# A change to a kernel

A Trainium2 kernel in raw Bass. Each change is traced through the code before it is run; then its result is given, and at the end why.

## The inputs

From the reference program:

~~~python
kernel_name = 'mk_decoder_preln_d2_seqx_r8_4de48b'
~~~

The reference program's inputs, by name, type and shape:

~~~text
x: float32 [64, 64, 256]
ctx_512: float32 [64, 64, 64]
L0_attn_norm_scale: float32 [256]
L0_attn_in_proj_w: float32 [256, 1284]
L0_attn_conv_weight: float32 [4, 512]
L0_attn_conv_bias: float32 [512]
L0_attn_A_log: float32 [4]
L0_attn_dt_bias: float32 [4]
L0_attn_D: float32 [512]
L0_attn_out_proj_w: float32 [512, 256]
L0_xattn_Wq: float32 [2048, 256]
L0_xattn_w_kc_q: float32 [16, 128, 192]
L0_xattn_w_kc_kv: float32 [16, 128, 64]
L0_xattn_W_qr: float32 [16, 192, 64]
L0_xattn_W_kr: float32 [16, 64, 64]
L0_xattn_Wo: float32 [256, 2048]
L0_ffn_Wr: float32 [256, 7]
L0_ffn_br: float32 [7]
L0_ffn_gate_bias: float32 [7]
L0_ffn_Wup: float32 [7, 256, 256]
L0_ffn_bup: float32 [7, 256]
L0_ffn_Wgate: float32 [7, 256, 256]
L0_ffn_bgate: float32 [7, 256]
L0_ffn_Wdown: float32 [7, 256, 256]
L0_ffn_bdown: float32 [7, 256]
L0_ffn_Wsu: float32 [256, 256]
L0_ffn_bsu: float32 [256]
L0_ffn_Wsg: float32 [256, 256]
L0_ffn_bsg: float32 [256]
L0_ffn_Wsd: float32 [256, 256]
L0_ffn_bsd: float32 [256]
L1_attn_time_decay: float32 [256]
L1_attn_time_first: float32 [256]
L1_attn_time_mix_key: float32 [1, 1, 256]
L1_attn_time_mix_value: float32 [1, 1, 256]
L1_attn_time_mix_receptance: float32 [1, 1, 256]
L1_attn_Wk: float32 [256, 256]
L1_attn_Wv: float32 [256, 256]
L1_attn_Wr: float32 [256, 256]
L1_attn_Wo: float32 [256, 256]
L1_ffn_gate_w: float32 [64, 256]
L1_ffn_mask_up_w: float32 [8, 256, 8]
L1_ffn_gate_proj_w: float32 [8, 176, 256]
L1_ffn_up_proj_w: float32 [8, 176, 256]
L1_ffn_down_proj_w: float32 [8, 256, 176]
L1_ffn_inv_map: int32 [8, 8]
~~~

## The kernel

This version passes the check below. Parts that the changes do not touch are left out, as marked.

~~~python
from contextlib import ExitStack
import numpy as np
import concourse.bass as bass
from concourse import mybir
# ... lines 5 to 10 stand in the diff
NT = 32
TB = 2
# ... lines 13 to 18 stand in the diff
NH = 16
NEG = -1.0e38
class Call:
    def __init__(self, select, args, kwargs):
# ... lines 23 to 28 stand in the diff
    n = 1
    for d in ap.shape[1:]:
        n *= d
    return n
def pointers(args):
    return sum(not isinstance(a, (int, float)) and a is not None and len(a.shape) == 2 and a.shape[1] == 1
               for a in args)
class Lengths:
    def matmul(self, out, lhsT, rhs, **_):
        return 4 * width(rhs) / 2.4
    def transpose(self, out, in_, ident):
        return 108
    def activation(self, out, in_, func, bias=0.0, **_):
        return 70 + width(out) / 1.2 + 93 * pointers([bias])
# ... lines 43 to 60 left out
    tensor_tensor_scan = scan
class PoolLengths(Lengths):
    def tensor_tensor(self, out, in0, in1, how):
        return 150 + width(out) * (2.1 if how != ALU.pow else 250)
    def tensor_scalar(self, out, *_):
# ... lines 66 to 71 stand in the diff
LAG = {"pe": 197, "act": 150, "dve": 128, "pool": 80, "sp": 2500}
class Ins:
    def __init__(self, queue, call, after, lane, job):
        self.queue, self.call, self.after, self.lane, self.job = queue, call, after, lane, job
        self.sem, self.step, self.value, self.end, self.used = None, 1, 0, None, False
class Queue:
    def __init__(self, name, sem, lengths):
        self.name, self.sem, self.lengths = name, sem, lengths
        self.lanes, self.pending, self.lane, self.job = {}, {}, -1, 0
        self.order = []
    def wait(self, *tokens):
        self.pending.setdefault(self.lane, []).extend(x for x in tokens if x is not None)
    def put(self, call, *tokens):
        self.wait(*tokens)
        ins = Ins(self, call, self.pending.pop(self.lane, []), self.lane, self.job)
        ins.sem = self.sem
        self.lanes.setdefault(self.lane, []).append(ins)
        return ins
    def dma(self, call, sem, *tokens):
        ins = self.put(call, *tokens)
        ins.sem, ins.step, ins.used = sem, 16, True
        return ins
    @property
    def last(self):
        lane = self.lanes.get(self.lane)
        return lane[-1] if lane else None
# ... lines 98 to 107 stand in the diff
def order(queues):
    clock = {q: 0.0 for q in queues}
    heads = {(q, lane): 0 for q in queues for lane in q.lanes}
    ready = {}
    counts = {}
    table = [0]
    def other(ins):
        t = TABLES.get(ins.call.args[2], 0) if ins.queue.name == "act" else 0
        return t if t != table[0] else 0
    left = sum(len(v) for q in queues for v in q.lanes.values())
    while left:
        best = None
        for (q, lane), n in heads.items():
            ins = q.lanes[lane][n] if n < len(q.lanes[lane]) else None
            if ins is None:
                continue
            at = ready.get(ins)
            if at is None:
                at = 0.0
                for dep in ins.after:
# ... lines 128 to 134 stand in the diff
            key = (max(at, clock[q]) + (SWITCH_NS if other(ins) else 0), ins.job)
            if best is None or key < best[0]:
                best = (key, q, lane, ins)
        assert best is not None, "the lanes wait for each other"
        (start, _), q, lane, ins = best
        heads[(q, lane)] += 1
        length = ins.call.on(q.lengths)
        if other(ins):
            table[0] = other(ins)
            start += TABLE_NS - SWITCH_NS
        clock[q] = start + length
        ins.end = clock[q]
        q.order.append(ins)
        left -= 1
    for q in queues:
        for ins in q.order:
            for dep in ins.after:
                dep.used = True
    for q in queues:
        for ins in q.order:
            if ins.used:
# ... lines 156 to 162 stand in the diff
}
def build(nc, t, out):
    ctx = ExitStack()
    with ctx:
        def sb(name, n, parts=P, dt=F32):
            return ctx.enter_context(nc.sbuf_tensor(name, [parts, n], dt))
        sems = {}
        def sem(name):
            if name not in sems:
                sems[name] = ctx.enter_context(nc.semaphore(name))
            return sems[name]
        SB = {n: sb("c_" + n, w) for n, w in {**CONSTS, **PARAMS}.items()}
        X = sb("X", NT * 256)[:, :].rearrange("p (t c) -> p t c", t=NT)
        Aw = sb("Aw", 2 * 1024)[:, :].rearrange("p (k n) -> p k n", k=2)
        Bw = sb("Bw", 8 * 256)[:, :].rearrange("p (h n) -> p h n", h=8)
        BIG = sb("BIG", 12448)
# ... lines 179 to 186 stand in the diff
        banks = [ctx.enter_context(nc.psum_tensor(f"ps{i}", [P, 512], F32)) for i in range(8)]
        def program():
            T = Queue("pe", sem("s_pe"), Lengths())
            V = Queue("dve", sem("s_dve"), Lengths())
            A = Queue("act", sem("s_act"), Lengths())
            G = Queue("pool", sem("s_pool"), PoolLengths())
            S = Queue("sp", sem("s_sp"), Lengths())
            queues = (T, V, A, G, S)
            ident = SB["ident"][:, :]
            loads = {}
            def load(name, dst, src, wait=()):
                s = sem("l_" + name)
                S.wait(*wait)
                loads[name] = S.dma(op(lambda e: e.dma_start, dst, src), s)
            for name in ("ident", "w_in", "nscale"):
                load(name, SB[name][:, :], t[name])
            xsem = []
            def load_x(n):
                xsem.append(S.dma(op(lambda e: e.dma_start, X[:, 4 * n:4 * n + 4, :],
                    t["x"][512 * n:512 * n + 512, :].rearrange("(t p) c -> p t c", p=P)),
                      sem(f"l_x{n}")))
            load_x(0)
            for name in ("convw", "convb", "dskip", "alog", "dtb", "tri", "gt", "w_out"):
                load(name, SB[name][:, :], t[name])
# ... lines 211 to 217 stand in the diff
            moe_b = BIG[:, 12288:12320].rearrange("p (a e k) -> p a e k", a=2, e=8)
            moe_r = BIG[:, 12320:12334].rearrange("p (k n) -> p k n", k=2)
            WG = BIG[:, 0:5632].rearrange("p (k n) -> p k n", k=2)
            WD = BIG[:, 5632:8448].rearrange("p (k n) -> p k n", k=11)
            MG = BIG[0:64, 8448:11264]
            MW = BIG[:, 11264:11392].rearrange("p (k n) -> p k n", k=2)
            GW = BIG[:, 11392:11520].rearrange("p (k n) -> p k n", k=2)
            PM = BIG[0:64, 11520:11584]
# ... lines 226 to 229 left out
            mix = SB["mix"][:, :].rearrange("p (m k) -> p m k", m=3)
            omx = om[:, :].rearrange("p (m k) -> p m k", m=3)
            td65v = td65[:, :].rearrange("p (k b s) -> p k b s", k=2, b=NB)
            tdf = SB["tdf"]
            def mm(out_ap, lhsT, rhs, start, stop):
                return op(lambda e: e.matmul, out_ap, lhsT, rhs, start=start, stop=stop, skip_group_check=True)
            half = V.put(op(lambda e: e.memset, mhalf[:, :], -0.5))
            win_ok = []
            V.wait(loads["w_in"], loads["nscale"])
            for k in range(2):
                win_ok.append(V.put(op(lambda e: e.tensor_scalar, w_in[:, k, :], w_in[:, k, :],
                    SB["nscale"][:, k:k + 1], None, ALU.mult)))
            win_ok = win_ok[-1]
            ea = A.put(op(lambda e: e.activation, acst[:, 0:4], SB["alog"][:, :], ACT.Exp), loads["alog"])
            a_ok = V.put(op(lambda e: e.tensor_scalar, acst[:, 4:8], acst[:, 0:4], -1.0, None, ALU.mult), ea)
            jobs = [0]
            class Thread:
                def __init__(self, i):
                    self.i, self.done, self.at = i, [], 0
# ... lines 249 to 254 stand in the diff
                    T.wait(self.free[b])
                    return b, banks[b]
                def start(self, blk=None, rank=0):
                    jobs[0] += 1
                    for q in queues:
                        q.lane, q.job = self.i, jobs[0]
                    self.ao = self.so = 0
                    for q in (V, G, S):
                        q.wait(*self.done)
                    if blk is not None:
                        for q in (V, G):
                            q.wait(*xdone.get(blk, ()))
                def cut(self, n, parts=P):
                    self.ao += n
                    assert self.ao <= ARENA, self.ao
                    return arenas[self.i][0:parts, self.ao - n:self.ao]
                def sm(self, n):
                    self.so += n
                    assert self.so <= SMALL, self.so
                    return stores[self.i][:, self.so - n:self.so]
                def end(self, blk=None):
                    self.done = [q.last for q in (T, V, A, G)]
                    if blk is not None:
                        xdone[blk] = list(self.done)
                    for q in queues:
                        q.lane, q.job = -1, 0
            xdone = {}
            threads = [Thread(i) for i in range(NTH)]
            def norm(th, blk, hview, rms=None):
                st = th.sm(12).rearrange("p (t c) -> p t c", t=TB)
                mv = th.sm(4).rearrange("p (t c) -> p t c", t=TB)
                w = th.sm(16).rearrange("p (a t) -> p a t", t=TB)
                V.wait(xsem[blk * TB // 4])
# ... lines 288 to 298 left out
                V.wait(g)
# ... lines 300 to 308 left out
            def turned(th, h, ready, dst):
                b, ps = th.bank()
                T.wait(loads["ident"])
                for k in range(2):
                    for i in range(TB):
                        tok = T.put(op(lambda e: e.transpose, ps[:, k * 256 + i * P:k * 256 + i * P + P],
                    h[:, i, k * P:k * P + P], ident), ready)
                th.free[b] = c = A.put(op(lambda e: e.activation, dst, ps[:, :].rearrange("p (k n) -> p k n", k=2)
                    if len(dst.shape) == 3 else
                    ps[:, :].rearrange("p (k b s) -> p k b s", k=2, b=NB),
                    ACT.Copy), tok)
                return c
            def stage1(th, blk):
                th.start(blk)
                t0 = blk * TB
                hl = th.cut(512).rearrange("p (t c) -> p t c", t=TB)
                h = th.cut(512).rearrange("p (t c) -> p t c", t=TB)
                hT = th.cut(512).rearrange("p (k n) -> p k n", k=2)
# ... lines 327 to 329 left out
                hn = norm(th, blk, lambda i, x: [(hl[:, i, :], x)], lambda i: h[:, i, :])
                xa = G.put(op(lambda e: e.tensor_tensor, X[:, t0:t0 + TB, :], X[:, t0:t0 + TB, :], hl[:, :, :], ALU.add), hn)
                ht = turned(th, h, hn, hT[:, :, :])
                dz = th.sm(64).rearrange("p (a c) -> p a c", a=8)
                b, ps = th.bank()
                T.wait(ht, win_ok)
# ... lines 336 to 344 left out
                v2 = V.put(op(lambda e: e.tensor_scalar, dz[:, 4, :], dz[:, 0, :], 0.0, None, ALU.max))
# ... lines 346 to 352 left out
                V.wait(loads["convw"], loads["convb"])
                for g in range(2):
# ... lines 355 to 360 left out
                    for f in range(2):
                        ff = 2 * g + f
                        src = ps[:, f * 256:f * 256 + 256]
# ... lines 364 to 389 left out
                T.wait(loads["tri"])
                for i in range(TB):
# ... lines 392 to 394 left out
                    E = cv[:, 2 * i:2 * i + 2, :].rearrange("p a (b n) -> p (a b) n", b=2)
# ... lines 396 to 399 left out
                    A.wait(xa)
                    th.free[b] = xt_ok = A.put(op(lambda e: e.activation,
                    xt[:, :, :], ps[:, :].rearrange("p (f n) -> p f n", f=4), ACT.Copy), tok)
                    G.wait(dt_ok, loads["gt"], bc_mm)
                    for f in range(4):
                        gh = G.put(op(lambda e: e.tensor_scalar, Gh[:, f, :], SB["gt"][:, :],
                                      dz[:, 6, 4 * i + f:4 * i + f + 1], 1.0, ALU.mult, ALU.mult))
                    b, ps2 = th.bank()
                    cb = T.put(mm(ps2[:, 0:P], BC[:, 0, ts], BC[:, 1, ts], True, True), bc_ok)
                    th.free[b] = cm = V.put(op(lambda e: e.tensor_tensor, cbm, ps2[:, 0:P], SB["tri"][:, :], ALU.mult),
                                            cb, loads["tri"])
# ... lines 411 to 422 left out
                    V.wait(loads["dskip"])
# ... lines 424 to 434 left out
            def products(th, hf):
# ... lines 436 to 446 left out
                for name, dst, src in (("wqr", wqr, t["wqr"][:, hs, :]), ("wkr", wkr, t["wkr"][:, hs, :]),
                                       ("wkcq", wkcq, t["wkcq"][:, :, hs, :]), ("wq", wq, t["wq"][:, hs, :]),
                                       ("wkc", wkc, t["wkc"][:, hs, :]), ("wo", wo, t["wo"][:, hs, :])):
                    L[name] = S.dma(op(lambda e: e.dma_start, dst, src), sem(f"l_{name}{hf}"))
# ... lines 451 to 496 left out
            def stage2(th, blk):
                th.start(blk)
                t0 = blk * TB
# ... lines 500 to 507 left out
                hT = pt_[:, 512:1024].rearrange("p (k n) -> p k n", k=2)
# ... lines 509 to 511 left out
                hn = norm(th, blk, lambda i, x: [(h[:, i, :], x)])
                cosb = SB["cos"][:, :].unsqueeze(1).broadcast_to([P, NB, 64])
                r1 = G.put(op(lambda e: e.tensor_tensor, R1[:, :, :], CT[:, :, :], cosb, ALU.mult), ct, loads["cos"], loads["sin"])
# ... lines 515 to 522 left out
                ht = turned(th, h, hn, hT[:, :, :])
# ... lines 524 to 528 left out
                T.wait(*pre_done)
# ... lines 530 to 539 left out
                for i in range(TB):
                    mxs = th.sm(16)
                    sms = th.sm(16)
                    for g in range(2):
# ... lines 544 to 549 left out
                        dst = Pm[:, 4 * g:4 * g + 4, :].rearrange("p h (e l) -> p (h e) l", e=2)
                        V.wait(pv_read)
# ... lines 552 to 555 left out
                    dst, dst, sms[:, 8 * g:8 * g + 8].unsqueeze(2).broadcast_to([P, 8, 64]), ALU.mult), v)
# ... lines 557 to 559 left out
                        A.wait(pv_read)
# ... lines 561 to 572 left out
                    th.free[b] = V.put(op(lambda e: e.tensor_tensor, X[:, t0 + i, :], ps[:, 0:256], X[:, t0 + i, :],
                    ALU.add), tok)
                th.end(blk)
            def load_moe():
                w = ()
                load("moe_r", moe_r, t["moe_r"], w)
                load("moe_b", moe_b, t["moe_b"], w)
                load("bdn", bdn[:, :], t["bdn"], w)
# ... lines 581 to 596 stand in the diff
                        tok = T.put(mm(ps[:, 8 * i:8 * i + 7], hT[:, k, i * P:i * P + P], moe_r[:, k, :],
                                       k == 0, k == 1), ht, loads["moe_r"])
                r = lambda n: th.sm(TB * n).rearrange("p (t n) -> p t n", t=TB)
                gl, W, W2, t8, ms, t2, gm, pr, mx, sm = (r(7), r(13), r(13), r(8), r(7), r(7), r(7), r(8), r(1), r(1))
                z = G.put(op(lambda e: e.memset, W[:, :, 7:13], 3.0e38))
                z = G.put(op(lambda e: e.memset, pr[:, :, 7:8], 1.0))
                bc = lambda n: SB[n][:, :].unsqueeze(1).broadcast_to([P, TB, 7])
                th.free[b] = v = V.put(op(lambda e: e.tensor_tensor,
                    gl[:, :, :], ps[:, 0:16].rearrange("p (t n) -> p t n", t=TB)[:, :, 0:7], bc("rb"), ALU.add),
                    tok, loads["rb"], loads["gb"])
                v = V.put(op(lambda e: e.tensor_tensor, W[:, :, 0:7], gl[:, :, :], bc("gb"), ALU.add), v, z)
                for i in range(TB):
# ... lines 609 to 614 stand in the diff
                v = V.put(op(lambda e: e.tensor_reduce, mx[:, :, 0], gm[:, :, :], AX, ALU.max), v)
                v = V.put(op(lambda e: e.tensor_tensor, gm[:, :, :], gm[:, :, :], mx[:, :, :].broadcast_to([P, TB, 7]),
                    ALU.subtract), v)
                a = A.put(op(lambda e: e.activation, gm[:, :, :], gm[:, :, :], ACT.Exp), v)
                v = V.put(op(lambda e: e.tensor_reduce, sm[:, :, 0], gm[:, :, :], AX, ALU.add), a)
# ... lines 620 to 688 stand in the diff
                t0 = blk * TB
                h = th.cut(512).rearrange("p (t c) -> p t c", t=TB)
                pad = lambda: th.cut(2 * NB * 65)
                flat = {}
                def p4(n):
# ... lines 694 to 696 left out
                H = p4("H")
                mx = [f4() for _ in range(3)]
                K, MX, E1, E2, GV = (p4(n) for n in ("K", "MX", "E1", "E2", "GV"))
                Vv = f4()
                C = mx[1]
# ... lines 702 to 707 stand in the diff
                for m in range(3):
                    for k in range(2):
                        g = G.put(op(lambda e: e.tensor_scalar, mx[m][:, k, :, :], H[:, k, :, 0:64], omx[:, m, k:k + 1], 1.0,
                                     ALU.mult, ALU.mult), ht, om_ok)
                        mok = V.put(op(lambda e: e.scalar_tensor_tensor, mx[m][:, k, :, :], H[:, k, :, 1:65],
                    mix[:, m, k:k + 1], mx[m][:, k, :, :],
                    ALU.mult, ALU.add), g)
# ... lines 715 to 719 left out
                    src = ps[:, :].rearrange("p (k b s) -> p k b s", k=2, b=NB)
# ... lines 721 to 729 left out
                pv, cu = slice(0, 64), slice(1, 65)
# ... lines 731 to 739 left out
                V.wait(vok)
# ... lines 741 to 775 left out
            def stage5(th, blk):
                th.start(blk)
                t0 = blk * TB
# ... lines 779 to 792 left out
                mk = SB["mk"][:, :].unsqueeze(2).broadcast_to([P, 8, 64])
                G.wait(loads["mk"], loads["mv"])
# ... lines 795 to 802 left out
                hn = norm(th, blk, views)
# ... lines 804 to 815 left out
                for i in range(TB):
                    mxs = th.sm(32).rearrange("p (g k) -> p g k", g=4)
                    sms = th.sm(32).rearrange("p (g k) -> p g k", g=4)
                    def scores(g):
                        b, ps = th.bank()
                        tok = T.put(mm(ps[:, :], QB[:, i, g, :], BK[:, i, :, :], True, True), qb, bk)
                        V.wait(tr[g % 2])
# ... lines 823 to 827 left out
                    for g in range(4):
# ... lines 829 to 834 left out
                        A.wait(ptr[g % 2])
# ... lines 836 to 853 left out
            def load_ffn():
                w = tuple(moe_last)
                load("WG", WG, t["wg"].rearrange("p (k n) -> p k n", k=2), w)
                load("MW", MW, t["mw"].rearrange("p (k n) -> p k n", k=2), w)
                load("GW", GW, t["gw"].rearrange("p (k n) -> p k n", k=2), w)
                load("WD", WD, t["wd"].rearrange("p (k n) -> p k n", k=11), w)
            def prep_ffn(th):
# ... lines 861 to 866 left out
                pm = V.put(op(lambda e: e.tensor_scalar, PM, f[:, 3, :], SB["eid"][0:64, 0:1], None, ALU.is_equal),
                           v, loads["eid"], *moe_last)
# ... lines 869 to 879 left out
            def stage6(th, blk):
                th.start(blk)
                t0 = blk * TB
                h = th.cut(512).rearrange("p (t c) -> p t c", t=TB)
                hT = th.cut(512).rearrange("p (k n) -> p k n", k=2)
                r = lambda n: th.cut(TB * n).rearrange("p (t n) -> p t n", t=TB)
                sc, we, t8 = r(64), r(64), r(8)
                mx = th.sm(32)
# ... lines 888 to 894 left out
                hn = norm(th, blk, lambda i, x: [(h[:, i, :], x)])
                ht = turned(th, h, hn, hT[:, :, :])
# ... lines 897 to 915 left out
                T.wait(*ffn_ok)
# ... lines 917 to 939 left out
                for i in range(TB):
                    ts = slice(i * P, i * P + P)
                    for g in range(8):
# ... lines 943 to 948 left out
                        V.wait(agr)
# ... lines 950 to 970 left out
            s_out = sem("s_out")
            om_ok = V.put(op(lambda e: e.tensor_scalar, om[:, :], SB["mix"][:, :], -1.0, 1.0, ALU.mult, ALU.add),
                          loads["mix"])
            tdn, tfn = acst[:, 16:18], SB["tdf"][:, 2:4]
            a = A.put(op(lambda e: e.activation, acst[:, 12:14], SB["tdf"][:, 0:2], ACT.Exp), loads["tdf"])
            v = V.put(op(lambda e: e.tensor_scalar, tdn, acst[:, 12:14], -1.0, None, ALU.mult), a)
            z = G.put(op(lambda e: e.memset, td65[:, :], 0.0))
            for k in range(2):
                v = V.put(op(lambda e: e.tensor_scalar, td65v[:, k, :, 1:65], td65v[:, k, :, 1:65], tdn[:, k:k + 1],
# ... lines 980 to 994 stand in the diff
        @block.vector
        def _(eng):
            V.play(eng)
        @block.scalar
        def _(eng):
            A.play(eng)
# ... lines 1001 to 1024 stand in the diff
    f = np.float32
    inv = (f(1.0) / np.power(f(10000.0), np.arange(0, 64, 2, dtype=f) / f(64))).astype(f)
    fr = np.arange(64, dtype=f)[:, None] * inv[None, :]
    s, c = np.repeat(np.sin(fr), 2, axis=-1).astype(f), np.repeat(np.cos(fr), 2, axis=-1).astype(f)
    s[:, :32] = -s[:, :32]
    col = np.arange(64)
    return {
        "ident": np.eye(128, dtype=f),
        "tri": (same & (i[:, None] <= i[None, :])).astype(f),
        "gt": (same & (i[:, None] > i[None, :])).astype(f),
        "cos": np.ascontiguousarray(np.concatenate([c, c])), "sin": np.ascontiguousarray(np.concatenate([s, s])),
        "mv": ((i[:, None] // 64) == ((col[None, :] // 8) % 2)).astype(f),
# ... lines 1037 to 1042 stand in the diff
    from concourse.bass_utils import run_bass_kernel_spmd
    a = {k: np.asarray(v) for k, v in inputs.items()}
    def ks(w, k=2):
        n = w.shape[-1]
        return w.reshape(k, 128, n).transpose(1, 0, 2).reshape(128, k * n)
    def rep(v):
        return np.broadcast_to(v.reshape(1, -1), (128, v.size))
# ... lines 1050 to 1070 left out
    up = np.concatenate([L0("ffn_Wup"), L0("ffn_Wsu")[None]])
# ... lines 1072 to 1103 left out
~~~

## The check

Each version is built for the chip and then run in the instruction-level simulator with its race detector on. The run must end, and the outputs must be finite and agree with the reference within bounds. A version can fail by a data race, a semaphore race, a deadlock, NaN or inf, wrong values, a read of memory that it has not written, or a refusal by the build. The simulator fills memory that was never written with NaN and refuses most reads of bytes that still belong to an earlier tile. The race detector takes semaphore waits and drains, with what follows from them, as order. Queue order serves between TensorE's matmuls and transposes, except in the row-tile case below; on another engine it does not order a compute instruction's write after an earlier compute instruction's read, whatever the distance. It also counts as data races, when nothing orders them, two engines on one PSUM bank and 32-partition quadrant, reads included; two matmuls from different row tiles of one tiling mode into one bank and quadrant; and two Pool instructions in which different Q7 cores both read or both write the same 16 partitions, the cores being counted from each operand's start partition. A wait on an engine's compute instruction covers its earlier compute instructions. Most reads of SBUF or PSUM bytes last written under another tensor's name are refused, padding included.

## Change 1, to the kernel above

~~~diff
--- before.py
+++ after.py
@@ -5,6 +5,8 @@
 ALU = mybir.AluOpType
 ACT = mybir.ActivationFunctionType
 F32 = mybir.dt.float32
+U32 = mybir.dt.uint32
+NJ = 70
 I32 = mybir.dt.int32
 AX = mybir.AxisListType.X
 P = 128
@@ -13,6 +15,7 @@
 NB = 4
 NBLK = NT // TB
 NTH = 3
+LATER1, LATER2 = 8, 3
 ARENA = 5680
 SMALL = 400
 LANE_BANKS = [(0, 1, 2), (3, 4, 5), (6, 7)]
@@ -23,6 +26,11 @@
         self.select, self.args, self.kwargs = select, args, kwargs
     def on(self, eng):
         return self.select(eng)(*self.args, **self.kwargs)
+class Made(Call):
+    def __init__(self, fn, ns):
+        self.fn, self.ns, self.args = fn, ns, (None, None, None)
+    def on(self, eng):
+        return self.ns if isinstance(eng, Lengths) else self.fn(eng)
 def op(select, *args, **kwargs):
     return Call(select, args, kwargs)
 def width(ap):
@@ -66,6 +74,8 @@
         return 150 + width(out) * 1.5
     def memset(self, out, _):
         return 40 + width(out) * 0.85
+    def indirect_dma_start(self, *_):
+        return 1000
 TABLES = {ACT.Exp: 1, ACT.Silu: 2, ACT.Ln: 3}
 TABLE_NS = 1283
 SWITCH_NS = 1283
@@ -98,10 +108,13 @@
     def play(self, eng):
         seen = {}
         for ins in self.order:
+            last = {}
             for dep in ins.after:
                 if seen.get(id(dep.sem), 0) < dep.value:
                     seen[id(dep.sem)] = dep.value
-                    eng.wait_ge(dep.sem, dep.value)
+                    last[id(dep.sem)] = dep.sem
+            for key, sem in last.items():
+                eng.wait_ge(sem, seen[key])
             done = ins.call.on(eng)
             if ins.used:
                 done.then_inc(ins.sem, ins.step)
@@ -128,7 +141,7 @@
                     if dep.end is None:
                         at = None
                         break
-                    at = max(at, dep.end + LAG[dep.queue.name] + (60 if q.name == "pe" else 0))
+                    at = max(at, dep.end + (LAG["sp"] if dep.step == 16 else LAG[dep.queue.name]) + (60 if q.name == "pe" else 0))
                 if at is None:
                     continue
                 ready[ins] = at
@@ -156,7 +169,8 @@
                 counts[id(ins.sem)] = counts.get(id(ins.sem), 0) + ins.step
                 ins.value = counts[id(ins.sem)]
     return max(clock.values())
-CONSTS = {"ident": 128, "tri": 128, "gt": 128, "cos": 64, "sin": 64, "mv": 64, "mk": 8, "mg": 8, "eid": 1}
+CONSTS = {"ident": 128, "tri": 128, "gt": 128, "cos": 64, "sin": 64, "mv": 64, "mk": 8, "mg": 8, "eid": 1,
+          "lt": 128, "one": 128, "jj": 70}
 PARAMS = {
     "w_in": 2 * 1284, "nscale": 2, "convw": 16, "convb": 4, "dskip": 4, "alog": 4, "dtb": 4, "w_out": 4 * 256,
     "rb": 7, "gb": 7, "mix": 6, "tdf": 4, "w_kvro": 8 * 256,
@@ -179,8 +193,17 @@
         acst = sb("acst", 64)
         mhalf = sb("mhalf", 8)
         td65 = sb("td65", 2 * NB * 65)
+        zrow = sb("zrow", 256)
         om = sb("om", 6)
         invt = sb("invt", 64, 64, I32)
+        MS = sb("MS", 224)[:, :].rearrange("p (e t) -> p e t", e=7)
+        PR = sb("PR", 224)[:, :].rearrange("p (e t) -> p e t", e=7)
+        pAB = sb("pAB", 64)[:, :].rearrange("p (a t) -> p a t", a=2)
+        posi = sb("posi", 64, P, U32)[:, :].rearrange("p (a t) -> p a t", a=2)
+        tei = sb("tei", 2 * NJ, P, I32)[:, :].rearrange("p (a t) -> p a t", a=2)
+        hd = nc.dram_tensor("rows_by_token", (NT * P, 256), F32).ap()
+        hs_d = nc.dram_tensor("rows_by_slot", (NJ * P, 256), F32).ap()
+        ys_d = nc.dram_tensor("results_by_slot", (NJ * P, 256), F32).ap()
         bdn = sb("bdn", 256, 8)
         arenas = [sb(f"arena{i}", ARENA) for i in range(NTH)]
         stores = [sb(f"small{i}", SMALL) for i in range(NTH)]
@@ -211,7 +234,7 @@
             load_x(1)
             for n in range(2, 8):
                 load_x(n)
-            for name in ("cos", "sin", "mv", "mk", "mg", "eid", "rb", "gb", "mix", "tdf", "w_kvro"):
+            for name in ("cos", "sin", "lt", "one", "jj", "mv", "mk", "mg", "eid", "rb", "gb", "mix", "tdf", "w_kvro"):
                 load(name, SB[name][:, :], t[name])
             load("invt", invt[:, :], t["invt"])
             UP, UG, UD = (BIG[:, 4096 * n:4096 * n + 4096].rearrange("p (e k n) -> p e k n", e=8, k=2) for n in range(3))
@@ -249,6 +272,8 @@
                     self.banks = LANE_BANKS[i]
                     self.free = {b: None for b in self.banks}
                     self.csem = sem(f"s_ctx{i}")
+                    self.esem = (sem(f"s_ea{i}"), sem(f"s_eb{i}"))
+                    self.rsem, self.wsem, self.gsem = sem(f"s_rd{i}"), sem(f"s_wr{i}"), sem(f"s_sw{i}")
                 def bank(self):
                     b = self.banks[self.at % len(self.banks)]
                     self.at += 1
@@ -581,16 +606,15 @@
                 for e in range(8):
                     load(f"moe{e}", BIG[:, 0:12288].rearrange("p (a e n) -> p a e n", a=3, e=8)[:, :, e, :],
                          t["moe_w"][:, e, :].rearrange("p (a n) -> p a n", a=3), w)
-            def stage3(th, blk):
+            def stage3(th, blk, shared=True):
                 th.start(blk)
                 t0 = blk * TB
                 h = th.cut(512).rearrange("p (t c) -> p t c", t=TB)
                 hT = th.cut(512).rearrange("p (k n) -> p k n", k=2)
-                U = [th.cut(512).rearrange("p (k n) -> p k n", k=2) for _ in range(2)]
-                Z = [th.cut(512).rearrange("p (k n) -> p k n", k=2) for _ in range(2)]
-                pT = th.cut(256, 8)
                 hn = norm(th, blk, lambda i, x: [(h[:, i, :], x)])
                 ht = turned(th, h, hn, hT[:, :, :])
+                rows_st.append(S.dma(op(lambda e: e.dma_start, hd[t0 * P:(t0 + TB) * P, :].rearrange("(t p) c -> p t c", p=P),
+                                        h[:, :, :]), th.wsem, hn))
                 b, ps = th.bank()
                 for i in range(TB):
                     for k in range(2):
@@ -609,6 +633,7 @@
                     v1 = V.put(op(lambda e: e.max, t8[:, i, :], W[:, i, :]), v)
                     v1 = V.put(op(lambda e: e.match_replace, W2[:, i, :], t8[:, i, :], W[:, i, :], -3.3e38), v1)
                 v = V.put(op(lambda e: e.tensor_tensor, ms[:, :, :], W2[:, :, 0:7], W[:, :, 0:7], ALU.not_equal), v1)
+                V.put(op(lambda e: e.tensor_copy, MS[:, :, t0:t0 + TB], ms.rearrange("p t e -> p e t")), v)
                 v = V.put(op(lambda e: e.tensor_scalar, t2[:, :, :], ms[:, :, :], 1e30, -1e30, ALU.mult, ALU.add), v)
                 v = V.put(op(lambda e: e.tensor_tensor, gm[:, :, :], gl[:, :, :], ms[:, :, :], ALU.mult), v)
                 v = V.put(op(lambda e: e.tensor_tensor, gm[:, :, :], gm[:, :, :], t2[:, :, :], ALU.add), v)
@@ -620,69 +645,228 @@
                 v = V.put(op(lambda e: e.reciprocal, sm[:, :, :], sm[:, :, :]), v)
                 prob = V.put(op(lambda e: e.tensor_tensor, pr[:, :, 0:7], gm[:, :, :], sm[:, :, :].broadcast_to([P, TB, 7]),
                     ALU.mult), v)
-                ups, downs = {}, [None] * 2
-                zfree = [None] * 2
-                def up(x):
-                    b, ps = th.bank()
-                    for f in range(2):
-                        for k in range(2):
-                            tok = T.put(mm(ps[:, f * 256:f * 256 + 256], UP[:, x, k, f * P:f * P + P], hT[:, k, :],
-                                           k == 0, k == 1), ht, loads[f"moe{x}"])
-                    A.wait(loads["moe_b"], zfree[x % 2])
-                    for f in range(2):
-                        a = A.put(op(lambda e: e.activation, U[x % 2][:, f, :], ps[:, f * 256:f * 256 + 256], ACT.Identity,
-                    bias=moe_b[:, 0, x, f:f + 1]), tok)
-                    th.free[b] = ups[x] = a
-                up(7)
-                order = [7, 0, 1, 2, 3, 4, 5, 6]
-                U_of = {}
-                for n, x in enumerate(order):
-                    b, ps = th.bank()
-                    u = U[x % 2]
-                    for f in range(2):
-                        for k in range(2):
-                            tok = T.put(mm(ps[:, f * 256:f * 256 + 256], UG[:, x, k, f * P:f * P + P], u[:, k, :],
-                                           k == 0, k == 1), ups[x])
-                    zz = Z[n % 2]
-                    A.wait(downs[n % 2])
-                    for f in range(2):
-                        a = A.put(op(lambda e: e.activation, zz[:, f, :], ps[:, f * 256:f * 256 + 256], ACT.Silu,
-                    bias=moe_b[:, 1, x, f:f + 1]), tok)
-                    th.free[b] = a
-                    zfree[x % 2] = zr = G.put(op(lambda e: e.tensor_tensor, zz[:, :, :], zz[:, :, :], u[:, :, :], ALU.mult), a)
-                    if n < 7:
-                        up(order[n + 1])
-                    if n == 1:
-                        b, ps = th.bank()
-                        for i in range(TB):
-                            tok = T.put(op(lambda e: e.transpose, ps[0:8, i * P:i * P + P], pr[:, i, :], ident), prob)
-                        th.free[b] = pt = V.put(op(lambda e: e.tensor_copy, pT, ps[0:8, 0:256]), tok)
-                    b, ps = th.bank()
-                    for i in range(TB):
-                        for k in range(2):
-                            last = k == 1 and n != 2
-                            tok = T.put(mm(ps[:, i * 256:i * 256 + 256], zz[:, k, i * P:i * P + P], UD[:, x, k, :],
-                                           k == 0, last), zr)
-                    downs[n % 2] = tok
-                    if n == 0:
-                        for i in range(TB):
-                            v = V.put(op(lambda e: e.tensor_tensor, X[:, t0 + i, :], ps[:, i * 256:i * 256 + 256],
-                    X[:, t0 + i, :], ALU.add), tok)
-                    else:
-                        for i in range(TB):
-                            v = V.put(op(lambda e: e.scalar_tensor_tensor,
-                    X[:, t0 + i, :], ps[:, i * 256:i * 256 + 256], pr[:, i, x:x + 1], X[:, t0 + i, :],
-                    ALU.mult, ALU.add), tok, prob, V.last)
-                    th.free[b] = v
+                routed.append(V.put(op(lambda e: e.tensor_copy, PR[:, :, t0:t0 + TB],
+                                       pr[:, :, 0:7].rearrange("p t e -> p e t")), prob))
+                b, ps = th.bank()
+                pT = th.cut(256, 8)
+                for i in range(TB):
+                    tok = T.put(op(lambda e: e.transpose, ps[0:8, i * P:i * P + P], pr[:, i, :], ident), prob)
+                th.free[b] = pt = V.put(op(lambda e: e.tensor_copy, pT, ps[0:8, 0:256]), tok)
                 b, ps = th.bank()
                 for i in range(TB):
                     tok = T.put(mm(ps[:, i * 256:i * 256 + 256], pT[:, i * P:i * P + P], bdn[:, :], True, True),
                                 pt, loads["bdn"])
+                th.free[b] = v = V.put(op(lambda e: e.tensor_tensor,
+                    X[:, t0:t0 + TB, :], ps[:, :].rearrange("p (t n) -> p t n", t=TB), X[:, t0:t0 + TB, :], ALU.add),
+                    tok)
+                if shared:
+                    shared_expert(th, t0, hT, ht, v)
+                th.end(blk)
+                th.done.append(rows_st[blk])
+            def shared_later(th, blk):
+                th.start(blk)
+                t0 = blk * TB
+                h = th.cut(512).rearrange("p (t c) -> p t c", t=TB)
+                hT = th.cut(512).rearrange("p (k n) -> p k n", k=2)
+                ld = S.dma(op(lambda e: e.dma_start, h[:, :, :],
+                              hd[t0 * P:(t0 + TB) * P, :].rearrange("(t p) c -> p t c", p=P)), th.rsem, rows_st[blk])
+                ht = turned(th, h, ld, hT[:, :, :])
+                shared_expert(th, t0, hT, ht, None)
+                th.end(blk)
+            def shared_expert(th, t0, hT, ht, xv):
+                u = th.cut(512).rearrange("p (k n) -> p k n", k=2)
+                zz = th.cut(512).rearrange("p (k n) -> p k n", k=2)
+                b, ps = th.bank()
+                for f in range(2):
+                    for k in range(2):
+                        tok = T.put(mm(ps[:, f * 256:f * 256 + 256], UP[:, 7, k, f * P:f * P + P], hT[:, k, :],
+                                       k == 0, k == 1), ht, loads["moe7"])
+                A.wait(loads["moe_b"])
+                for f in range(2):
+                    a = A.put(op(lambda e: e.activation, u[:, f, :], ps[:, f * 256:f * 256 + 256], ACT.Identity,
+                                 bias=moe_b[:, 0, 7, f:f + 1]), tok)
+                th.free[b] = a
+                b, ps = th.bank()
+                for f in range(2):
+                    for k in range(2):
+                        tok = T.put(mm(ps[:, f * 256:f * 256 + 256], UG[:, 7, k, f * P:f * P + P], u[:, k, :],
+                                       k == 0, k == 1), a)
+                for f in range(2):
+                    a = A.put(op(lambda e: e.activation, zz[:, f, :], ps[:, f * 256:f * 256 + 256], ACT.Silu,
+                                 bias=moe_b[:, 1, 7, f:f + 1]), tok)
+                th.free[b] = a
+                zr = V.put(op(lambda e: e.tensor_tensor, zz[:, :, :], zz[:, :, :], u[:, :, :], ALU.mult), a)
+                b, ps = th.bank()
+                for i in range(TB):
+                    for k in range(2):
+                        tok = T.put(mm(ps[:, i * 256:i * 256 + 256], zz[:, k, i * P:i * P + P], UD[:, 7, k, :],
+                                       k == 0, k == 1), zr)
                 th.free[b] = V.put(op(lambda e: e.tensor_tensor,
                     X[:, t0:t0 + TB, :], ps[:, :].rearrange("p (t n) -> p t n", t=TB), X[:, t0:t0 + TB, :], ALU.add),
-                    tok, V.last)
-                th.end(blk)
+                    tok, xv)
+            rows_st, routed, tabled, scattered, stored = [], [], [], [], []
+            def clear_slots():
+                z = G.put(op(lambda e: e.memset, zrow[:, :], 0.0))
+                hv = hs_d.rearrange("(j p) c -> p j c", p=P)
+                for c in range(0, NJ, 14):
+                    cleared.append(S.dma(op(lambda e: e.dma_start, hv[:, c:c + 14, :],
+                                            zrow[:, :].unsqueeze(1).broadcast_to([P, 14, 256])), sem("s_clr"), z))
+            cleared = []
+            def tables(th):
+                th.start()
+                w = lambda: th.cut(224)
+                tot, exc, pos, t1, t2, one = (w() for _ in range(6))
+                e3 = lambda a: a.rearrange("p (e t) -> p e t", e=7)
+                te3 = lambda a: a.rearrange("p (e t) -> p t e", e=7)
+                s_ = th.sm(100)
+                Cp, n, kp, E, base = s_[:, 0:8], s_[:, 8:15], s_[:, 16:23], s_[:, 24:31], s_[:, 32:39]
+                z7 = s_[:, 40:47]
+                mxa, mxb = th.cut(32), th.cut(32)
+                ni = th.cut(16)
+                le = th.cut(NJ * 7)
+                te = th.cut(NJ)
+                msf, prf = MS.rearrange("p e t -> p (e t)"), PR.rearrange("p e t -> p (e t)")
+                z = G.put(op(lambda e: e.memset, one, 1.0))
+                z = G.put(op(lambda e: e.memset, s_[:, 0:48], 0.0))
+                b, ps = th.bank()
+                T.wait(loads["lt"], loads["one"], *routed)
+                T.put(mm(ps[:, 0:224], SB["lt"][:, :], msf, True, True))
+                tok = T.put(mm(ps[:, 256:480], SB["one"][:, :], msf, True, True))
+                v = V.put(op(lambda e: e.tensor_copy, tot, ps[:, 256:480]), tok)
+                v = V.put(op(lambda e: e.tensor_tensor_scan, exc, one, tot, 0.0, ALU.mult, ALU.add), v, z)
+                v = V.put(op(lambda e: e.tensor_copy, Cp[:, 1:8], e3(exc)[:, :, 31]), v)
+                v = V.put(op(lambda e: e.tensor_tensor, exc, exc, tot, ALU.subtract), v)
+                v = V.put(op(lambda e: e.tensor_tensor, n, Cp[:, 1:8], Cp[:, 0:7], ALU.subtract), v)
+                v = V.put(op(lambda e: e.tensor_scalar, n, n, 127.0, None, ALU.add), v)
+                nii = ni[:, 0:7].bitcast(I32)
+                v = V.put(op(lambda e: e.tensor_copy, nii, n), v)
+                v = V.put(op(lambda e: e.tensor_scalar, nii, nii, 7, 7, ALU.arith_shift_right,
+                             ALU.logical_shift_left), v)
+                v = V.put(op(lambda e: e.tensor_copy, kp, nii), v)
+                v = V.put(op(lambda e: e.tensor_tensor_scan, E, z7, kp, 0.0, ALU.add, ALU.add), v)
+                v = V.put(op(lambda e: e.tensor_tensor, base, E, kp, ALU.subtract), v)
+                v = V.put(op(lambda e: e.tensor_tensor, base, base, Cp[:, 0:7], ALU.subtract), v)
+                v2 = V.put(op(lambda e: e.tensor_tensor, le.rearrange("p (j e) -> p j e", e=7),
+                              SB["jj"][:, :].unsqueeze(2).broadcast_to([P, NJ, 7]),
+                              E.unsqueeze(1).broadcast_to([P, NJ, 7]), ALU.is_ge), v, loads["jj"])
+                v2 = V.put(op(lambda e: e.tensor_reduce, te, le.rearrange("p (j e) -> p j e", e=7), AX, ALU.add), v2)
+                v2 = V.put(op(lambda e: e.tensor_scalar, te, te, 6.0, 512.0, ALU.min, ALU.mult), v2)
+                v2 = V.put(op(lambda e: e.tensor_copy, tei[:, 0, :], te), v2)
+                v2 = V.put(op(lambda e: e.tensor_scalar, te, te, 2.0 / 512.0, None, ALU.mult), v2)
+                te_ok = V.put(op(lambda e: e.tensor_copy, tei[:, 1, :], te), v2)
+                v = V.put(op(lambda e: e.tensor_tensor, pos, exc, ps[:, 0:224], ALU.add), v)
+                th.free[b] = v
+                v = V.put(op(lambda e: e.tensor_tensor, e3(pos), e3(pos),
+                             base.unsqueeze(2).broadcast_to([P, 7, 32]), ALU.add), v)
+                v = V.put(op(lambda e: e.tensor_scalar, t1, msf, -1.0e6, 1.0e6, ALU.mult, ALU.add), v)
+                v = V.put(op(lambda e: e.tensor_tensor, t1, t1, pos, ALU.add), v)
+                v = V.put(op(lambda e: e.tensor_reduce, mxa, te3(t1), AX, ALU.min), v)
+                v = V.put(op(lambda e: e.scalar_tensor_tensor, t2, pos, 1.0, msf, ALU.add, ALU.mult), v)
+                v = V.put(op(lambda e: e.tensor_reduce, mxb, te3(t2), AX, ALU.max), v)
+                v = V.put(op(lambda e: e.tensor_copy, posi[:, 0, :], mxa), v)
+                v = V.put(op(lambda e: e.tensor_tensor, e3(t1), e3(t1), mxa.unsqueeze(1).broadcast_to([P, 7, 32]),
+                             ALU.is_equal), v)
+                v = V.put(op(lambda e: e.tensor_tensor, e3(t2), e3(t2), mxb.unsqueeze(1).broadcast_to([P, 7, 32]),
+                             ALU.is_equal), v)
+                v = V.put(op(lambda e: e.tensor_scalar, mxb, mxb, 1.0, None, ALU.subtract), v)
+                pos_ok = V.put(op(lambda e: e.tensor_copy, posi[:, 1, :], mxb), v)
+                v = V.put(op(lambda e: e.tensor_tensor, t1, t1, prf, ALU.mult), v)
+                v = V.put(op(lambda e: e.tensor_reduce, pAB[:, 0, :], te3(t1), AX, ALU.add), v)
+                v = V.put(op(lambda e: e.tensor_tensor, t2, t2, prf, ALU.mult), v)
+                v = V.put(op(lambda e: e.tensor_reduce, pAB[:, 1, :], te3(t2), AX, ALU.add), v)
+                tabled.extend((te_ok, pos_ok, v))
+                th.end()
+            def scatter(th, n):
+                th.start()
+                h = th.cut(2048).rearrange("p (t c) -> p t c", t=8)
+                ld = S.dma(op(lambda e: e.dma_start, h[:, :, :],
+                              hd[n * 1024:n * 1024 + 1024, :].rearrange("(t p) c -> p t c", p=P)), th.rsem, *rows_st)
+                for i in range(8):
+                    for a in range(2):
+                        idx = bass.IndirectOffsetOnAxis(ap=posi[:, a, 8 * n + i:8 * n + i + 1], axis=0)
+                        g = G.dma(op(lambda e: e.indirect_dma_start, hs_d, idx, h[:, i, :], None), th.gsem,
+                                  ld, tabled[1], *cleared)
+                scattered.append(g)
+                th.end()
+                th.done.append(g)
+            regs = {}
+            def expert_load(q, lane, row, j):
+                def fn(eng):
+                    regs[q.name, lane] = eng.value_load(tei[0:1, row, j:j + 1], min_val=0,
+                                                        max_val=3072 if row == 0 else 12)
+                return Made(fn, 300)
+            def expert_mm(lane, out_ap, lhsT, base, start, stop):
+                return Made(lambda eng: eng.matmul(out_ap, lhsT, BIG[:, bass.ds(regs["pe", lane] + base, 256)],
+                                                   start=start, stop=stop, skip_group_check=True), 427)
+            def expert_act(lane, out_ap, in_ap, func, base):
+                m = Made(lambda eng: eng.activation(out_ap, in_ap, func,
+                                                    bias=BIG[:, bass.ds(regs["act", lane] + base, 1)]), 280)
+                m.args = (None, None, func)
+                return m
+            def experts(th, js):
+                th.start()
+                B = {}
+                for n, j in enumerate(js):
+                    cu = lambda: th.cut(256)
+                    B[j] = dict(h=cu(), hT=cu(), u=cu(), uT=cu(), g=cu(), z=cu())
+                    B[j]["ld"] = S.dma(op(lambda e: e.dma_start, B[j]["h"], hs_d[j * P:j * P + P, :]), th.esem[n],
+                                       *scattered)
+                for j in js:
+                    turn_rows(th, B[j], "h", "hT", B[j]["ld"])
+                for step, (src, dst, w0, out) in enumerate((("hT", "u", 0, "uT"), ("uT", "g", 4096, "z"),
+                                                            ("z", "h", 8192, None))):
+                    for j in js:
+                        T.wait(tabled[0], *(loads[f"moe{e}"] for e in range(7)))
+                        T.put(expert_load(T, th.i, 0, j))
+                        b, ps = th.bank()
+                        T.wait(B[j][src + "_ok"])
+                        for k in range(2):
+                            tok = T.put(expert_mm(th.i, ps[:, 0:256], B[j][src][:, k * P:k * P + P],
+                                                  w0 + k * 256, k == 0, k == 1))
+                        th.free[b] = B[j][dst + "_ok"] = V.put(op(lambda e: e.tensor_copy, B[j][dst], ps[:, 0:256]),
+                                                               tok)
+                    for j in js:
+                        if out is None:
+                            stored.append(S.dma(op(lambda e: e.dma_start, ys_d[j * P:j * P + P, :], B[j]["h"]),
+                                                th.wsem, B[j]["h_ok"]))
+                            continue
+                        b, ps = th.bank()
+                        for k in range(2):
+                            tok = T.put(op(lambda e: e.transpose, ps[:, k * P:k * P + P],
+                                           B[j][dst][:, k * P:k * P + P], ident), B[j][dst + "_ok"])
+                        A.wait(tabled[0], loads["moe_b"])
+                        A.put(expert_load(A, th.i, 1, j))
+                        for k in range(2):
+                            a = A.put(expert_act(th.i, B[j][out][:, k * P:k * P + P], ps[:, k * P:k * P + P],
+                                                 ACT.Identity if step == 0 else ACT.Silu,
+                                                 12288 + 16 * step + k), tok)
+                        th.free[b] = a
+                        if step == 1:
+                            a = G.put(op(lambda e: e.tensor_tensor, B[j]["z"], B[j]["z"], B[j]["uT"], ALU.mult), a)
+                        B[j][out + "_ok"] = a
+                th.end()
                 moe_last.extend(th.done)
+                th.done.append(stored[-1])
+            def turn_rows(th, bj, src, dst, ready):
+                b, ps = th.bank()
+                for k in range(2):
+                    tok = T.put(op(lambda e: e.transpose, ps[:, k * P:k * P + P], bj[src][:, k * P:k * P + P], ident),
+                                ready)
+                th.free[b] = bj[dst + "_ok"] = A.put(op(lambda e: e.activation, bj[dst], ps[:, 0:256], ACT.Copy), tok)
+            def combine(th, blk, ya, yb):
+                t0 = blk * TB
+                for i in range(TB):
+                    for a, y in enumerate((ya, yb)):
+                        idx = bass.IndirectOffsetOnAxis(ap=posi[:, a, t0 + i:t0 + i + 1], axis=0)
+                        g = G.dma(op(lambda e: e.indirect_dma_start, y[:, i * 256:i * 256 + 256], None, ys_d, idx),
+                                  th.gsem, tabled[1], *stored)
+                v = None
+                for i in range(TB):
+                    for a, y in enumerate((ya, yb)):
+                        v = V.put(op(lambda e: e.scalar_tensor_tensor, X[:, t0 + i, :], y[:, i * 256:i * 256 + 256],
+                                     pAB[:, a, t0 + i:t0 + i + 1], X[:, t0 + i, :], ALU.mult, ALU.add),
+                                  g, v, tabled[2])
+                return v
             moe_last = []
             def stage4(th, blk):
                 th.start(blk)
@@ -702,6 +886,7 @@
                 D = h.rearrange("p k (b s) -> p k b s", b=NB)
                 for n, w, val in (("H", H, 0.0), ("K", K, NEG), ("E1", E1, 0.0), ("E2", E2, 0.0), ("GV", GV, 0.0)):
                     z = G.put(op(lambda e: e.memset, w[:, :, :, 0:1], val))
+                V.wait(combine(th, blk, mx[1].rearrange("p k b s -> p (k b s)"), mx[2].rearrange("p k b s -> p (k b s)")))
                 hn = norm(th, blk, lambda i, x: [(h[:, i, :], x)])
                 A.wait(z)
                 ht = turned(th, h, hn, H[:, :, :, 1:65])
@@ -980,15 +1165,22 @@
                              None, ALU.add), v, z)
             td_ok = G.put(op(lambda e: e.memset, td65v[:, :, :, 0:1], NEG), v)
             load_moe()
-            plan(threads, products, (stage1, stage2, stage3, stage4, stage5), load_ffn, prep_ffn, stage6)
+            clear_slots()
+            plan(threads, products, stage1, stage2, stage3, shared_later, tables, scatter, experts, stage4, stage5,
+                 load_ffn, prep_ffn, stage6)
             return queues
         T, V, A, G, S = program()
         print("estimated", order((T, V, A, G, S)) / 1000)
         block = ctx.enter_context(nc.Block())
+        totals = {}
         @block.sync
         def _(eng):
             S.play(eng)
-            eng.wait_ge(sem("s_out"), 16 * NT)
+            for ins in S.order + G.order:
+                if ins.step == 16:
+                    totals[id(ins.sem)] = (ins.sem, ins.value)
+            for s_, value in totals.values():
+                eng.wait_ge(s_, value)
         @block.tensor
         def _(eng):
             T.play(eng)
@@ -1001,24 +1193,41 @@
         @block.gpsimd
         def _(eng):
             G.play(eng)
-def plan(lanes, products, stages, load_ffn, prep_ffn, last):
+def plan(lanes, products, stage1, stage2, stage3, shared_later, tables, scatter, experts, stage4, stage5, load_ffn,
+         prep_ffn, stage6):
     turn = [0]
     def lane():
         turn[0] += 1
         return lanes[turn[0] % len(lanes)]
-    n = len(stages)
-    for d in range(NBLK + n - 1):
+    for d in range(NBLK + 2):
         if d in (0, 1):
             products(lane(), 2 * d)
             products(lane(), 2 * d + 1)
-        for s in range(n):
-            if 0 <= d - s < NBLK:
-                stages[s](lane(), d - s)
-        if d == NBLK + 1:
-            load_ffn()
+        if d < NBLK:
+            stage1(lane(), d)
+        if 0 <= d - 1 < NBLK:
+            stage2(lane(), d - 1)
+        if 0 <= d - 2 < NBLK:
+            stage3(lane(), d - 2, d - 2 < NBLK - LATER1 - LATER2)
+    tables(lane())
+    for n in range(4):
+        scatter(lane(), n)
+    for b in range(NBLK - LATER1 - LATER2, NBLK - LATER2):
+        shared_later(lane(), b)
+    for j in range(0, NJ, 2):
+        experts(lane(), (j, j + 1))
+    for b in range(NBLK - LATER2, NBLK):
+        shared_later(lane(), b)
+    load_ffn()
+    for d in range(NBLK + 2):
+        if d < NBLK:
+            stage4(lane(), d)
+        if 0 <= d - 1 < NBLK:
+            stage5(lane(), d - 1)
+        if d == 1:
             prep_ffn(lane())
-    for b in range(NBLK):
-        last(lane(), b)
+        if 0 <= d - 2 < NBLK:
+            stage6(lane(), d - 2)
 def constants():
     i = np.arange(128)
     same = (i[:, None] // 64) == (i[None, :] // 64)
@@ -1037,6 +1246,9 @@
         "mk": (((i[:, None] % 64) // 8) == np.arange(8)[None, :]).astype(f),
         "mg": (((i[:, None] % 64) // 8) == np.arange(8)[None, :]).astype(f),
         "eid": i[:, None].astype(f),
+        "lt": (i[:, None] < i[None, :]).astype(f),
+        "one": np.ones((128, 128), f),
+        "jj": np.ascontiguousarray(np.broadcast_to((np.arange(NJ, dtype=f) * 128)[None, :], (128, NJ))),
     }
 def kernel(**inputs):
     import concourse.bacc as bacc
~~~

### Trace

1. The diff in order.
 - Constants `U32`, `NJ = 70`, `LATER1, LATER2 = 8, 3`; class `Made`; a Pool length for the indirect DMA.
 - `play` merges the waits of one instruction to one per semaphore; `order` uses a lag of 2500 for DMA tokens.
 - New tensors: `lt`, `one`, `jj`, `zrow`, `MS`, `PR`, `pAB`, `posi`, `tei`, and DRAM `hd`, `hs_d`, `ys_d`. New semaphores per lane: `esem`, `rsem`, `wsem`, `gsem`.
 - `stage3` keeps routing, stores its rows to `hd`, and does the shared expert only if `shared`.
 - New functions: `shared_later`, `shared_expert`, `clear_slots`, `tables`, `scatter`, `experts`, `combine`, with the helpers `expert_load`, `expert_mm`, `expert_act` and `turn_rows`. `moe_last.extend(th.done)` now stands in `experts`.
 - `stage4` combines first. The end waits cover every DMA semaphore. `plan` is rewritten.

2. Space. Old columns: constants 593, parameters 5698, X 8192, Aw and Bw 4096, BIG 12448, the small tensors 918, arenas 17040, stores 1200, in all 50185. New: 128+128+70+256+224+224+64+64+140 = 1298. The sum is 51483 columns, 205932 bytes, against about 212992 usable by the Trainium skill's SBUF page. It fits with about 6.9 KiB over. `tables` cuts 1984 columns of 5680 and 100 of 400.

3. Do the slots suffice? Six pads of 3.0e38 among the top eight leave two experts per token, so 8192 rows. Rounded up over seven experts, at most floor((8192+889)/128) = 70 tiles, which is `NJ`.

4. The table arithmetic. `lt[k,m] = k<m` as lhsT gives the exclusive count over partitions. The scan over (e t) makes inclusive totals, `exc - tot` exclusive ones. `base = E - kp - Cp[0:7]` turns the global rank into a padded slot. `te` counts experts whose end is at or below 128j, and is capped at 6. The row offset is 512·e, the bias offset 2·e. In BIG, `p (a e n)` with n=512 puts UP at 512e + 256k, UG at +4096 and UD at +8192, so `base = w0 + k*256` is right. The bias at 12288+16·step+2e+k matches `moe_b`. Each V instruction carries `v` or `v2`, so in-place writes follow their reads.

5. DMA semaphores: can a later DMA fill an earlier count? `gsem` in `scatter` gets 16 increments of 16, and only the last `g` (256) is awaited. `th.done`, which holds the last `g`, makes a second scatter on that lane wait before issuing. `wsem` in `stage3`: `th.done.append(rows_st[blk])` puts that token in front of the lane's next S instruction. In `experts` two stores share `wsem`, and `stored[-1]` stands for both. `combine` waits on `*stored`, merged by `play` to the greatest value per semaphore. `s_clr` is awaited at 80 only. No premature count appears.

6. `expert_load` returns None, so `then_inc` would fail if it were ever a dependency. `q.last` at `th.end()` is a matmul on T and an activation on A, never the load, so `used` stays False. The loads wait on `tabled[0]`, and the registers are keyed by queue and lane. How many registers `value_load` may take is not settled by the printed lines.

7. `experts`, first job (0, 1): the load of `h` waits for `*scattered`. T transposes after `ld`, A writes `hT`, T multiplies, V copies `u`. The write of `h` in step 3 follows T tokens later than its transposes. The next job's `ld` waits on `th.done`, which includes `stored[-1]`, so the store's read of `h` is over. PSUM reuse goes through `T.wait(self.free[b])`.

8. `combine` in `stage4`: gathers go to `mx[1]`, `mx[2]`; G's later `mx[m]` writes wait on `ht`, which follows `hn`, and the first V instruction of `norm` waits for the last combine add. `posi` and `pAB` come from `tabled`. These accesses are ordered.

9. Removed waits: the old `stage3` ended with `moe_last.extend(th.done)` for every block. That list is what `load_ffn` uses: `w = tuple(moe_last)`, then `load("WG", WG, ..., w)` into `BIG[:, 0:5632]`. Now only `experts` extends it. Who else reads BIG's expert weights? `shared_expert` does, through `UP[:, 7, k, ...]` at columns 3584:4096, `UG[:, 7, ...]` at 7680:8192, and `UD[:, 7, ...]` at 11776:12288.

10. Does every `shared_expert` come before the tokens in `moe_last`? Blocks 0 to 4 do it in `stage3`, before `tables`. Blocks 5 to 12 run in `shared_later` before the experts, on lanes whose last expert job comes later, so those lanes' T tokens cover their reads. Blocks 13, 14, 15 run after the loop over `experts((68, 69))`, one on each lane, and `shared_later` adds nothing to `moe_last`.

11. Could a T token cover them anyway, since T is one queue? Take the lane whose expert job holds the last T instruction in `moe_last`. Its own `shared_later` matmuls come after that instruction in the same lane, so no T value in the list reaches them. V, A and G tokens of expert jobs follow T work up to that instruction. Only an early-finishing lane could be covered by chance, and the last one cannot be. That block must also first wait for `stored[-1]` and reload `h` from `hd`, so its matmuls are well behind.

12. Does S hold WG back? `load_ffn` runs with lane -1, job 0. Its only dependencies are `w`; earlier lane -1 entries are the loads and the clears. `order` makes WG ready about 150 after the last expert engine instruction, while the shared block's `ld` waits a DMA lag of 2500 for the store. Even on S behind that `ld`, nothing on S waits for the T matmul.

13. So the DMA of WG writes columns 0:5632 while T's `mm(ps, UP[:, 7, ...], hT)` of that block is to read 3584:4096, with no semaphore between them. WD at 5632:8448 meets `UG[:, 7]` at 7680:8192 likewise. The T waits in `shared_expert` are `ht` and `loads["moe7"]`, which concern the old contents. UD at 11776 and `moe_b` at 12288 lie past PM's end at 11584 and are not hit.

14. Weighing. Routing, slots, counts and expert arithmetic hold on the printed lines. The unordered write of WG and WD over the shared expert's weights exists on every schedule, for at least one block. It would also corrupt values, but the detector should report the pair of accesses first. The forecast is a data race on BIG between the feed-forward weight loads and the late shared-expert matmuls.

Verdict before the run: it fails with a data race (chance of passing: 5 in 100).

### Result

The version failed with a data race.

~~~text
RaceCondition: Single-core race (core 0)
WRITE(BIG) without proper synchronization with prior op READ(BIG) which is PE instruction #3806, but this WRITE is only synchronized with PE instructions through #3805. The current op is SDMA packets on HWDGE queue of SP (qSPDynamicHW) engines 0,1,2,3,4,5,6,7,8,9,10,11,12,13,14,15 (#275 on engine 0).
Prior Instruction I-10162 :  PE Matmult out=[dt.float32@ps6_set+256:[[512, 128], [1, 256]]] in=[dt.float32@arena2_set+768:[[5680, 128], [1, 256]], dt.float32@BIG_set+3968:[[12448, 128], [1, 128]]] start_tensor_calc=False stop_tensor_calc=True tile_size=(128, 128) tile_position=(0, 0)  update:S[s_pe]++1
Current Instruction I-680 :  SP DMACopy wait:S[s_pool]>=378 out=[dt.float32@BIG_set:[[12448, 128], [1, 5632]]] in=[dt.float32@in_wg_set:[[5632, 128], [1, 5632]]] queue=qSPDynamicHW mode=Copy oob_is_err=True cce_op=AluOpType.bypass single_packet=False ant_dge_precooked=True  update:S[l_WG]+=16
~~~

## Trying a fix

Steps 9 to 13 found this. PE #3806 reads `BIG` at 3968, `UP[:, 7]` with k=1, f=1, from arena2 in a late `shared_later`. The `WG` write waits only through #3805, because `moe_last` lacks that job's tokens; `shared_later` must add them.

~~~diff
--- before.py
+++ after.py
@@ -674,4 +674,5 @@
                 shared_expert(th, t0, hT, ht, None)
                 th.end(blk)
+                moe_last.extend(th.done)
             def shared_expert(th, t0, hT, ht, xv):
                 u = th.cut(512).rearrange("p (k n) -> p k n", k=2)
~~~

`plan` calls `load_ffn` after the last three `shared_later` jobs, so `w` then holds their final PE, Vector, Scalar and Pool tokens. The loads of `WG` and `WD` and the write of `PM` follow every shared-expert read. No space or DMA count changes, and no waited job depends on these loads. The main risk lies in the gathers, `stage4` and later stages, which the first fault may have hidden, and in the final values. Chance of passing: 77 in 100.

The patched version passed the check.

The run confirms that no race is left in the check; the patched version was not run on a chip. The patch cures the fault and gives up the overlap of the feed-forward weight loads with the last three shared blocks. The forecast's "their final PE, Vector, Scalar and Pool tokens" is wrong for Pool: `shared_later` puts nothing on `G`, so that token is the lane's expert job's.

## Why change 1 failed

The check's rule decides: a DMA's write must be ordered by semaphore waits or drains, or by what follows from them, after each earlier engine read of the same bytes. By the Trainium skill's overview, engines synchronize only through semaphores, so a chip could multiply by overwritten weights. Before the change the wait was there, because `stage3` held the shared expert and ended each block with `moe_last.extend(th.done)`.

The trace in hindsight. The forecast was right. Steps 9 to 13 decided it.

Step 5 says of the scatter semaphore "only the last `g` (256) is awaited"; four scatters on three lanes take one lane's second `g` to 512.

Step 4 says "Each V instruction carries `v` or `v2`"; the first one in `tables`, the copy into `tot`, carries `tok` and neither `v` nor `v2`.

Step 12 says "about 150 after the last expert engine instruction"; a job's last engine instruction is the V copy, and `LAG` gives "dve" 128.

Step 13 gives the T waits in `shared_expert` as `ht` and `loads["moe7"]`. The UG matmuls also wait for `a`, the UD matmuls for `zr`, and `th.bank()` adds `self.free[b]`, but none of these is a token of the WG or WD load.

None of these points touches the finding. Step 6's register doubt is settled for the check by the patched version, which keeps those loads.

To carry over. When a change moves some readers of a buffer to after the place whose tokens guard its reuse, list every reader of the columns to be overwritten and check that each one's last instruction is covered by the awaited tokens.
